# A change to a kernel

A Trainium2 kernel in raw Bass. Each change is traced through the code before it is run; then its result is given, and at the end why.

## The inputs

The reference program's inputs, by name, type and shape:

~~~text
x: float32 [8192, 32]
src: int32 [262144]
dst: int32 [262144]
edge_attr_32: float32 [262144, 32]
edge_attr_4: float32 [262144, 4]
edge_type_64: int32 [262144]
edge_weight: float32 [262144]
L0_gnn_weight: float32 [64, 32, 32]
L3_gnn_W1: float32 [32, 64]
L3_gnn_b1: float32 [64]
L3_gnn_W2: float32 [64, 256]
L3_gnn_b2: float32 [256]
L3_gnn_si_w0: float32 [8, 8]
L3_gnn_si_w1: float32 [8, 8]
~~~

## The kernel

This version passes the check below. Parts that the changes do not touch are left out, as marked.

~~~python
from contextlib import ExitStack
import concourse.bass as bass
from concourse import mybir
P = 128
F = 32
TILES = 16
CHUNK = TILES * P
SLOTS = 4
GROUP = 4
MUL = 8
HALF = 1024
SLOT = 64
LANES = 4
SAMPLE = 4
STEP = 32
# ... lines 16 to 22 stand in the diff
ACT = mybir.ActivationFunctionType
F32 = mybir.dt.float32
# ... lines 25 to 27 left out
AX = mybir.AxisListType
# ... lines 29 to 32 left out
WN = 4 * MUL * MUL
# ... lines 34 to 44 left out
def build(nc, x, src, dst, edge_attr_32, edge_attr_4, edge_type_64, edge_weight, L0_gnn_weight,
          L3_gnn_W1, L3_gnn_b1, L3_gnn_W2, L3_gnn_b2, L3_gnn_si_w0, L3_gnn_si_w1, out):
    NODES = x.shape[0]
    EDGES = src.shape[0]
    RELS = L0_gnn_weight.shape[0]
    BLOCKS = NODES // P
    CHUNKS = EDGES // CHUNK
    COLS = CHUNKS * TILES
    ROUNDS = CHUNKS // SLOTS
    KT = COLS // P
    HIS = NODES // P
# ... lines 56 to 60 left out
    with ExitStack() as ctx:
        def sb(name, shape, dt=F32):
            return ctx.enter_context(nc.sbuf_tensor(name, shape, dt))
        def sem(name):
            return ctx.enter_context(nc.semaphore(name))
# ... lines 66 to 78 left out
        key_i = sb("key_i", [P, COLS], I32)
# ... lines 80 to 100 left out
        ident = sb("ident", [P, P])
# ... lines 102 to 108 left out
        idx = sb("idx", [P, SLOTS, TILES], I32)
# ... lines 110 to 126 left out
        found_row = sb("found_row", [1, P + 2])
        found_col = sb("found_col", [P, 1])
# ... lines 129 to 141 left out
        csr = cut((BLOCKS + 2) * SLOT * 2).bitcast(I32).rearrange("p (b k w) -> p b k w", k=SLOT, w=2)
        stage_w = [cut(HIS * STRIP_D).rearrange("p (h d) -> p h d", d=STRIP_D) for _ in range(2)]
        stage_c = [cut(HIS * STRIP_D // 2).bitcast(F16).rearrange("p (h d) -> p h d", d=STRIP_D) for _ in range(2)]
        half_cols = HALF_D * (P + 4 * HIS) // 2
        half_at = [table_out[:, :, :].rearrange("p a b -> p (a b)")[:, 0:half_cols], cut(half_cols)]
        assert taken[0] == ARENA - 2 * TILES * P
        def half_part(h, at, width):
# ... lines 149 to 156 stand in the diff
        step_lo = [a[:, 0:STEP * P // 2].bitcast(BF16).rearrange("p (g c j) -> p g c j", g=STEP // LANES, j=LANES)
                   for a in step_at]
        step_hi = [a[:, STEP * P // 2:].bitcast(BF16).rearrange("p (g c j) -> p g c j", g=STEP // LANES, j=LANES)
# ... lines 160 to 163 left out
        taken[0] = (BLOCKS + 2) * SLOT * 2
# ... lines 165 to 207 left out
        psum = ctx.enter_context(nc.psum_tensor("psum", [P, 8, 512], F32))
# ... lines 209 to 212 left out
        bank_slot = psum[:, 6, :]
# ... lines 214 to 237 left out
        slot_freed = sem("slot_freed")
# ... lines 239 to 242 left out
        idx_in = [sem(f"idx_in_{s}") for s in range(SLOTS)]
# ... lines 244 to 250 left out
        first_ready = sem("first_ready")
        packed = sem("packed")
# ... lines 253 to 264 stand in the diff
        c_stored = [sem("c_stored_0"), sem("c_stored_1")]
        found_ready = sem("found_ready")
        found_turned = sem("found_turned")
# ... lines 268 to 293 left out
        q_ready = sem("q_ready")
        half_a = sem("half_a")
        half_v = sem("half_v")
        folds = sem("folds")
        msg_ready = sem("msg_ready")
# ... lines 299 to 308 left out
        def numbers_at(eng, ap, least, most):
            return nc.values_load_multi_w_load_instructions(
                ap, [eng.engine], min_val=least, max_val=most,
                skip_runtime_bounds_check_because="worked out on the chip within these bounds")[1]
        def blocks_of(eng, c):
            return numbers_at(eng, meta[0:1, bass.ds(c, 1), :].rearrange("a c k -> a (c k)"), 0, BLOCKS)
        def is_dense(eng):
            return numbers_at(eng, dense_ok[0:1, 0:1], 0, 1)[0]
# ... lines 317 to 322 stand in the diff
            by_lane = lambda a: a.rearrange("(p e) -> p e", p=P)
            sp.dma_start(x_lin, x.rearrange("(p b) f -> p b f", p=P)).then_inc(x_lin_in, 16)
            sp.dma_start(dst_c, by_lane(dst)).then_inc(dst_c_in, 16)
            sp.dma_start(src_c, by_lane(src)).then_inc(edges_c, 16)
            sp.dma_start(w_c, by_lane(edge_weight.bitcast(I32))).then_inc(edges_c, 16)
            sp.dma_start(cols3_of(dst_i), edge_cols(dst)).then_inc(loaded, 16)
            sp.dma_start(cols3_of(src_i), edge_cols(src)).then_inc(loaded, 16)
            sp.dma_start(cols3(key_i), edge_cols(edge_type_64)).then_inc(loaded, 16)
            sp.dma_start(xn[:, :, :], node_rows(x)).then_inc(x_loaded, 16)
            sp.wait_ge(packed, 3)
            sp.dma_start(records[0:EDGES, :].rearrange("(p e) w -> p e w", p=P), rec).then_inc(records_out, 16)
            sp.dma_start(records[EDGES:, :], pad[:, :].bitcast(I32)).then_inc(records_out, 16)
            sp.wait_ge(zeroed, 1)
            for q in range(4):
                sp.dma_start(w1[F * q:F * q + F, 0:HID], L3_gnn_W1).then_inc(w3_loaded, 16)
                sp.dma_start(w_self[F * q:F * q + MUL, 0:MUL], L3_gnn_si_w0).then_inc(w3_loaded, 16)
                for m in range(3):
                    sp.dma_start(w_self[F * q + MUL + m:F * q + F:3, MUL + m:F:3], L3_gnn_si_w1, allow_slow_non_contiguous=True
                                 ).then_inc(w3_loaded, 16)
            sp.dma_start(bias1[0:HID, :], L3_gnn_b1.rearrange("(h a) -> h a", a=1)).then_inc(w3_loaded, 16)
            sp.dma_start(w2_raw[0:HID, :], L3_gnn_W2).then_inc(w3_loaded, 16)
# ... lines 344 to 359 stand in the diff
                                         ).then_inc(edges_in[s], 16)
                            sp.dma_start(sh[:, s, :, :].rearrange("p j f -> p (j f)"),
# ... lines 362 to 368 stand in the diff
                for k in range(2):
                    sp.wait_ge(stored[k], 16 * (CHUNKS // 2))
            def load_strips(l):
                matrix, his = ((adj, SUPER), (counts, 2 * SUPER))[l - 1]
                parts = HIS // his
                for n in range(SUPERS * parts):
                    strip, part_hi = n // parts, n % parts
                    if n >= LOADS:
                        sp.wait_ge(strip_used[l - 1], n - LOADS + 1)
                    elif l == 2:
                        sp.wait_ge(strip_used[0], SUPERS * SUPER - LOADS + n + 1)
# ... lines 380 to 389 left out
            with sp.Else():
                strips_stored(w_stored)
                strips_stored(c_stored)
                sp.dma_start(cols3_of(weight), edge_cols(edge_weight)).then_inc(weight_in, 16)
# ... lines 394 to 397 left out
        def _(pool):
# ... lines 399 to 402 left out
            pool.iota(dst_of[:, :], [[P, BLOCKS + 2]], base=0, channel_multiplier=1).then_inc(iota_done, 1)
            pool.wait_ge(first_ready, 1)
            pool.wait_ge(records_out, 32)
            for b in range(BLOCKS):
                pool.indirect_dma_start(
                    csr[:, b, :, :].rearrange("p k w -> p (k w)"), None, records,
                    bass.IndirectOffsetOnAxis(ap=first_at[:, b:b + 1], axis=0)).then_inc(csr_in, 16)
            for k in range(2):
                pool.wait_ge(table_stored[k], 16 * (BLOCKS // TABLE_GROUP))
            due = [pool.alloc_register(f"idx_due_{s}") for s in range(SLOTS)]
            for s in range(SLOTS):
                pool.reg_mov(due[s], 16)
# ... lines 415 to 422 stand in the diff
                            pool.indirect_dma_start(
                                gathered[:, s, j, :], None, rows[l],
                                bass.IndirectOffsetOnAxis(ap=idx[:, s, j:j + 1], axis=0),
# ... lines 426 to 434 left out
        def _(act):
# ... lines 436 to 440 left out
            for k in range(4):
                act.wait_ge(x_turned, k + 1)
                act.copy(table_xT[:, 512 * k:512 * k + 512], psum[:, 4 + k, :]).then_inc(xT_ready, 1)
# ... lines 444 to 468 left out
            def onehots(l, c, s):
                act.wait_ge(windows_done[l], c + 1)
                for j in range(TILES):
                    a = act.activation(onehot[:, s % 2, j, :], iota1[:, :], ACT.Square, scale=-1.0,
                                       bias=key_all[:, bass.ds(c * TILES + j, 1)])
# ... lines 474 to 479 left out
            act.reg_mov(squares, 1)
            def strip_rows(c, s, due, stored):
# ... lines 482 to 507 stand in the diff
            dense = is_dense(act)
            def strip_sums(l, parts):
                for n in range(SUPERS):
# ... lines 511 to 514 left out
                    for q in range(2):
                        a = act.copy(
                            strip_sum[0:lanes].rearrange("p (q a s d) -> p q a s d", q=2, a=2, s=SLOTS)[:, q],
# ... lines 518 to 524 stand in the diff
                strip_sums(1, HIS // SUPER)
            with act.Else():
# ... lines 527 to 529 left out
            with act.If(dense):
                strip_sums(2, HIS // (2 * SUPER))
# ... lines 532 to 538 stand in the diff
                act.wait_ge(x_turned, g + 5)
                act.wait_ge(self_made, g + 1)
                act.copy(group_xT[:, :], bank_t[:, 0:P]).then_inc(xT_ready, 1)
            def hidden_units(c, s):
                act.wait_ge(edges_turned, c + 1)
                act.wait_ge(hidden_made, c * GROUP + 1)
                act.copy(edge_T[:, :], bank_t).then_inc(edge_T_ready, 1)
# ... lines 546 to 562 left out
                    scale_rows(c + 1, (s + 1) % SLOTS, it if s + 1 < SLOTS else it + 1)
                onehots(3, c, s)
# ... lines 565 to 571 stand in the diff
                beside(CHUNKS - SLOTS + s, s, ROUNDS - 1, following=s + 1 < SLOTS)
            normalise(3)
            act.wait_ge(rows_out[3], 16)
        @block.tensor
        def _(pe):
# ... lines 577 to 584 left out
            def table_group(g):
                for n in range(4):
                    for h in range(2):
# ... lines 588 to 590 left out
                        for q in (2 * h, 2 * h + 1):
                            mm = pe.matmul(psum[:, q, :], table_xT[F * q:F * q + F, P * g:P * g + P],
                                           rel_w[F * q:F * q + F, 512 * n:512 * n + 512],
                                           start=True, stop=True, tile_position=(F * q, 0))
                        mm.then_inc(table_mm, 1)
# ... lines 596 to 599 left out
            def turn_ranges():
                pe.wait_ge(setup, SETUP_MINMAX)
                pe.transpose(psum[:, 5, 0:P], dst_min[:, :], ident[:, :]).then_inc(turned, 1)
                pe.transpose(psum[:, 6, 0:P], dst_max[:, :], ident[:, :]).then_inc(turned, 1)
                pe.wait_ge(setup, SETUP_COL)
                pe.transpose(psum[0:1, 5, 0:P], col_min[:, 0:1], ident[:, :]).then_inc(turned, 1)
                pe.transpose(psum[0:1, 6, 0:P], col_min[:, 1:2], ident[:, :]).then_inc(turned, 1)
                pe.wait_ge(setup, SETUP_ROW)
                pe.matmul(psum[:, 5, 0:P], ones[:, :], row_min[0:1, 0, :], start=True, stop=True).then_inc(turned, 1)
            def count_step(m):
                pe.wait_ge(step_ready, m + 1)
                for u in range(STEP):
                    mm = pe.matmul(psum[:, 7, 0:HIS], step_lo[m % 2][:, u // LANES, :, u % LANES],
                                   step_hi[m % 2][:, u // LANES, :, u % LANES],
                                   start=(m == 0 and u == 0), stop=(m == STEPS - 1 and u == STEP - 1))
                mm.then_inc(step_used, 1)
            def sum_before():
                pe.wait_ge(hist, 1)
                pe.matmul(psum[0:HIS, 4, 0:1], sums[:, :], one_col[:, :], start=True, stop=True).then_inc(prefix, 1)
# ... lines 619 to 633 left out
            def scatter(l, s, tiles):
                for j in tiles:
                    message = msg[:, s % 2, j, :] if l == 3 else gathered[:, s, j, :]
                    mm = pe.matmul(bank_s[:, 0:message.shape[-1]], onehot[:, s % 2, j, :], message,
                                   start=(j == 0), stop=(j == TILES - 1))
                return mm
            extras = pe.alloc_register("pe_extras")
            pe.reg_mov(extras, 0)
# ... lines 642 to 648 stand in the diff
                        scatter(l, s, range(TILES)).then_inc(extra["scattered"], 1)
                        pe.wait_ge(extra["added"], n + 1)
                        pe.reg_add(extras, extras, 1)
            def scatter_chunk(l, c, s, rows_due):
                pe.wait_ge(rows_in[l][s], rows_due)
                if l == 1:
                    pe.wait_ge(weighted, c + 1)
                pe.wait_ge(onehot_ready[l], c + 1)
# ... lines 657 to 720 stand in the diff
            def dense_strips(l, his):
                parts = HIS // his
                lanes = P if l == 1 else 3 * F
                banks = 2 * l - 2
                def turn_strip(n):
# ... lines 726 to 728 left out
                    for q in range(4):
                        mm = pe.matmul(psum[:, 4 + banks + n % 2, F * q:F * q + F], strip_sum[0:lanes, P * q:P * q + P],
                                       stack[0:lanes, :], start=True, stop=True)
                    mm.then_inc(strip_turned[l - 1], 1)
                for n in range(SUPERS):
                    if n >= 2:
                        pe.wait_ge(strip_out[l - 1], n - 1)
                    for m in range(parts):
# ... lines 737 to 741 left out
                        for k in range(his):
                            hi = his * m + k
                            if l == 1:
                                g = hi % 4
                                mm = pe.matmul(psum[F * g:F * g + F, banks + n % 2, :].rearrange("p (s d) -> p s d", d=STRIP_D),
                                               xn[:, hi, :], by_hi[:, k, :, :], start=(hi < 4), stop=(hi >= HIS - 4),
                                               tile_position=(0, F * g))
                            else:
                                mm = pe.matmul(psum[0:lanes, banks + n % 2, :].rearrange("p (s d) -> p s d", d=STRIP_D),
                                               x_parts[:, hi, :, :].rearrange("p k f -> p (k f)"), by_hi[:, k, :, :],
                                               start=(hi == 0), stop=(hi == HIS - 1))
                        mm.then_inc(strip_used[l - 1], 1)
# ... lines 754 to 766 left out
                dense_strips(2, 2 * SUPER)
# ... lines 768 to 774 stand in the diff
                pe.wait_ge(xT_ready, g + 5)
                pe.wait_ge(self_added, g + 1)
                for q in range(4):
                    mm = pe.matmul(psum[:, q, 0:F], group_xT[F * q:F * q + F, :], w_self[F * q:F * q + F, :],
                                   start=True, stop=True, tile_position=(F * q, 0))
                mm.then_inc(self_made, 1)
            pe.wait_ge(self_added, BLOCKS // 4 + 1)
# ... lines 782 to 789 left out
            def hidden_units(c):
                pe.wait_ge(edge_T_ready, c + 2)
                for q in range(GROUP):
                    pe.wait_ge(hidden_ready, c * GROUP + (q + 1))
                    pe.matmul(bank_h[q % 2][0:HID + 1, :], w1[F * q:F * q + F, :], edge_T[F * q:F * q + F, :],
                              start=True, stop=True, tile_position=(F * q, 0)).then_inc(hidden_made, 1)
            def edge_weights(c, s, g):
# ... lines 797 to 799 left out
                for q in range(GROUP):
                    mm = pe.matmul(pair[g % 2][:, WN * q:WN * q + WN], hidden[:, s % 2, q, P * g:P * g + P], w2[:, :],
                                   start=True, stop=True)
                mm.then_inc(w_made, 1)
            def chunk3(c, s, it, prev=True, following=True):
                if following:
                    turn_edges(c + 1, (s + 1) % SLOTS, it if s + 1 < SLOTS else it + 1)
                for g in range(GROUP):
# ... lines 808 to 810 left out
                    if prev and g >= 1:
                        if g == 1:
                            pe.wait_ge(onehot_ready[3], c)
                            pe.wait_ge(msg_ready, c * GROUP + 1)
                            pe.wait_ge(added[3], c)
                        mm = scatter(3, (s - 1) % SLOTS, (range(5), range(5, 11), range(11, TILES))[g - 1])
                if prev:
                    mm.then_inc(scattered[3], 1)
                    scatter_extra(3, c - 1, (s - 1) % SLOTS)
            turn_edges(0, 0, 0)
# ... lines 821 to 827 stand in the diff
                chunk3(CHUNKS - SLOTS + s, s, ROUNDS - 1, following=s + 1 < SLOTS)
            pe.wait_ge(onehot_ready[3], CHUNKS)
            pe.wait_ge(msg_ready, CHUNKS * GROUP + 1)
            pe.wait_ge(added[3], CHUNKS)
            scatter(3, SLOTS - 1, range(TILES)).then_inc(scattered[3], 1)
            scatter_extra(3, CHUNKS - 1, SLOTS - 1)
        @block.vector
        def _(dve):
            chain = [0]
            def link(ins):
                chain[0] += 1
                ins.then_inc(setup, 1)
                dve.wait_ge(setup, chain[0])
# ... lines 841 to 844 left out
            dve.memset(bias1[:, :], 1.0)
# ... lines 846 to 852 stand in the diff
            link(dve.tensor_copy(iota1[:, :], iota_i[:, :]))
            link(dve.tensor_copy(part[:, :], part_i[:, :]))
            link(dve.tensor_scalar(part1[:, :], part[:, :], 1.0, None, ALU.add))
            dve.tensor_scalar(ident[:, :], iota1[:, :], part1[:, 0:1], None, ALU.is_equal).then_inc(ident_done, 1)
            made = [0]
            def pack_link(ins):
                made[0] += 1
                ins.then_inc(csr_setup, 1)
                dve.wait_ge(csr_setup, made[0])
# ... lines 862 to 895 left out
            dve.scalar_tensor_tensor(key_i[:, :], src_i, float(RELS), key_i[:, :], ALU.mult,
                                     ALU.add).then_inc(keys_ready, 1)
# ... lines 898 to 944 left out
            def normalise(l):
# ... lines 946 to 961 left out
                dve.tensor_reduce(st1[:, :], sq[:, :, :], AX.X, ALU.add).then_inc(std_done, 1)
# ... lines 963 to 966 left out
            dve.wait_ge(table_mm, 2 * BLOCKS)
            link(dve.memset(acc[:, :, :], 0.0))
            def slots_made(ins, due):
                ins.then_inc(slots, 1)
                dve.wait_ge(slots, due)
# ... lines 972 to 985 left out
            def take_slots(turn, due):
                dve.wait_ge(slots_turned, turn)
                w_slot = bank_slot[:, 2 * P:3 * P]
                slots_made(dve.tensor_copy(slot_T[:, 0, :], bank_slot[:, 0:P]), due(1))
                slots_made(dve.tensor_copy(slot_T[:, 1, :], bank_slot[:, P:2 * P]), due(2))
                slots_made(dve.tensor_copy(slot_T[:, 2, :], w_slot), due(3))
                slots_made(dve.tensor_tensor(slot_w[:, 0, :], w_slot, slot_T[:, 2, :], ALU.subtract), due(4))
                slots_made(dve.tensor_copy(slot_T[:, 3, :], slot_w[:, 0, :]), due(5))
                slots_made(dve.tensor_tensor(slot_w[:, 1, :], slot_w[:, 0, :], slot_T[:, 3, :], ALU.subtract), due(6))
                slots_made(dve.tensor_copy(slot_T[:, 4, :], slot_w[:, 1, :]), due(7))
            def half_strip(s, h, due, made):
                wide = lambda k, n: slot_T[:, k, 32 * s + HALF_D * h:32 * s + HALF_D * h + HALF_D].rearrange(
# ... lines 998 to 1004 stand in the diff
                                  ALU.is_equal).then_inc(half_ready, 1)
                dve.tensor_tensor(oh_hi[h], over(iota_hi, HIS), wide(1, HIS), ALU.is_equal).then_inc(hi_made, 1)
                dve.wait_ge(hi_made, made)
                for x in range(3):
                    last = dve.tensor_tensor(oh_w[h][x], oh_hi[h], wide(2 + x, HIS), ALU.mult)
                last.then_inc(half_ready, 1)
# ... lines 1011 to 1018 left out
            def add_window(l, b0, c, before, fold, folded_sem, done):
                if l == 3:
# ... lines 1021 to 1025 left out
                    dve.wait_ge(fold, before + 1)
                    dve.tensor_tensor(folded[:, MUL:F], folded_q[:, :], bank_s[:, MA:MQ], ALU.add
                                      ).then_inc(folded_sem, 1)
                    dve.wait_ge(folded_sem, before + 1)
# ... lines 1030 to 1034 left out
            def add_chunk(l, c, s):
                first_block, second_block, end_block = blocks_of(dve, c)
# ... lines 1037 to 1039 left out
                with dve.If(second_block < end_block):
                    cols = bass.ds(c * TILES, TILES)
                    dve.wait_ge(added[l], c + 2)
# ... lines 1043 to 1049 stand in the diff
                        dve.tensor_scalar(window[:, :], window[:, :], float(P), None, ALU.add
                                          ).then_inc(extra["moved"], 1)
# ... lines 1052 to 1055 left out
                        dve.tensor_scalar(mod1[:, :], mod_out[:, :], 1.0, None, ALU.add).then_inc(extra["mod1"], 1)
# ... lines 1057 to 1073 left out
                        if l < 3:
                            dve.sem_inc(extra["fold"], 1)
                            dve.sem_inc(extra["folded"], 1)
                        dve.wait_ge(extra["added"], n + 1)
                        dve.reg_add(extras, extras, 1)
                if l < 3:
                    dve.sem_inc(slot_freed, 1)
                dve.sem_inc(windows_done[l], 1)
            def scatter_layer(l):
                def weigh(c, s, rows_due):
                    dve.wait_ge(rows_in[l][s], rows_due)
# ... lines 1085 to 1124 stand in the diff
            link(dve.tensor_scalar(found_row[:, 1:2], found_row[:, 0:1], float(EDGES), None, ALU.is_equal))
            dve.tensor_copy(dense_ok[:, :], found_row[:, 1:2]).then_inc(dense_known, 1)
            normalise(0)
            def take_strips(l):
                for n in range(SUPERS):
                    dve.wait_ge(strip_turned[l - 1], n + 1)
                    dve.tensor_copy(acc[:, 4 * n:4 * n + 4, :].rearrange("p b f -> p (b f)"),
                                    psum[:, 2 + 2 * l + n % 2, 0:P]).then_inc(strip_added[l - 1], 1)
                dve.wait_ge(strip_added[l - 1], SUPERS)
                dve.sem_inc(slot_freed, CHUNKS)
# ... lines 1135 to 1143 left out
            with dve.If(dense):
                dve.wait_ge(x_ready, 2)
                link(dve.tensor_copy(x_parts[:, :, 0, :], xn[:, :, :]))
                link(dve.tensor_tensor(rest, xn[:, :, :], x_parts[:, :, 0, :], ALU.subtract))
                link(dve.tensor_copy(x_parts[:, :, 1, :], rest))
                link(dve.tensor_tensor(rest, rest, x_parts[:, :, 1, :], ALU.subtract))
                dve.tensor_copy(x_parts[:, :, 2, :], rest).then_inc(parts_ready, 1)
                take_strips(2)
            with dve.Else():
                scatter_layer(2)
# ... lines 1154 to 1160 stand in the diff
            def messages(c, s, it):
                dve.wait_ge(rows_in[3][s], it * (16 * TILES) + 16 * TILES)
# ... lines 1163 to 1169 left out
                dve.tensor_reduce(zs[:, :, 0:MUL], cprod[:, :, :, :], AX.X, ALU.add).then_inc(c_ready, 1)
                dve.wait_ge(c_ready, c + 1)
                dve.wait_ge(z_scaled, c + 1)
                for g in range(GROUP):
# ... lines 1174 to 1179 left out
                    dve.wait_ge(q_ready, group + 1)
                    dve.tensor_tensor(prod_q[:, :, :, :], split(w[:, :, A_END:Q_END], MUL),
                                      over_o(gathered[:, s, tiles, 0:MUL], MUL), ALU.mult).then_inc(pq_ready, 1)
                    dve.wait_ge(half_a, group + 1)
                    dve.tensor_tensor(prod_a[:, :, :, :], split(w[:, :, 0:A_END], 2 * MUL),
                                      over_o(zs[:, tiles, 0:2 * MUL], 2 * MUL), ALU.mult).then_inc(a_ready, 1)
                    dve.wait_ge(half_v, group + 1)
# ... lines 1187 to 1193 left out
                    dve.wait_ge(msg_ready, group + 1)
                    dve.tensor_reduce(q_sum[:, :, :], prod_q[:, :, :, :], AX.X, ALU.add).then_inc(q_ready, 1)
                    dve.wait_ge(a_ready, group + 1)
                    dve.tensor_tensor(split(to[:, :, 0:MA], MUL), prod_a[:, :, :, 0:MUL], prod_a[:, :, :, MUL:],
                                      ALU.add).then_inc(half_a, 1)
                    dve.wait_ge(pair_free, group + 3)
                    half = prod_v[:, :, :, :, :].rearrange("p j m o i -> p j (m o) i")
                    dve.tensor_tensor(split(to[:, :, MQ:MSG], 4), half[:, :, :, 0:4], half[:, :, :, 4:8], ALU.add
                                      ).then_inc(half_v, 1)
                    dve.wait_ge(q_ready, group + 2)
                    dve.tensor_tensor(split(to[:, :, MA:MQ], 3),
                                      q_sum[:, :, :].unsqueeze(3).to_broadcast([P, GROUP, MUL, 3]),
                                      sh1[:, tiles].unsqueeze(2).to_broadcast([P, GROUP, MUL, 3]), ALU.mult
                                      ).then_inc(msg_ready, 1)
            def release(c):
                dve.wait_ge(msg_ready, c * GROUP + (GROUP + 1))
                dve.sem_inc(z_free, 1)
                dve.sem_inc(slot_freed, 1)
            messages(0, 0, 0)
            release(0)
            for s in range(1, SLOTS):
# ... lines 1215 to 1221 stand in the diff
                    release(it * SLOTS + s)
            add_chunk(3, CHUNKS - 1, SLOTS - 1)
            dve.wait_ge(added[3], CHUNKS + 1)
# ... lines 1225 to 1241 left out
~~~

## The check

Each version is built for the chip and then run in the instruction-level simulator with its race detector on. The run must end, and the outputs must be finite and agree with the reference within bounds. A version can fail by a data race, a semaphore race, a deadlock, NaN or inf, wrong values, a read of memory that it has not written, or a refusal by the build. The simulator fills memory that was never written with NaN and refuses most reads of bytes that still belong to an earlier tile.

## Change 1, to the kernel above

~~~diff
--- before.py
+++ after.py
@@ -16,7 +16,8 @@
 BITS = 13
 STRIP_D = 64
 HALF_D = 16
-GROUP_D = 8
+GROUP_D = 4
+GROUPS = 8
 SUPER = 8
 LOADS = 6
 ALU = mybir.AluOpType
@@ -149,8 +150,10 @@
             a = half_at[h][:, at * HALF_D // 2:(at + width) * HALF_D // 2].bitcast(BF16)
             return a.rearrange("p (g c j) -> p g c j", g=HALF_D // LANES, j=LANES)
         oh_lo = [half_at[h][:, 0:HALF_D * P // 2].bitcast(BF16).rearrange("p (d c) -> p d c", c=P) for h in range(2)]
-        oh_hi = [half_part(h, P, HIS) for h in range(2)]
-        oh_w = [[half_part(h, P + HIS * (x + 1), HIS) for x in range(3)] for h in range(2)]
+        oh_both = [half_part(h, P, 2 * HIS) for h in range(2)]
+        oh_hi = [a[:, :, HIS:2 * HIS, :] for a in oh_both]
+        oh_w = [[oh_both[h][:, :, 0:HIS, :], half_part(h, P + 2 * HIS, HIS), half_part(h, P + 3 * HIS, HIS)]
+                for h in range(2)]
         taken[0] = 0
         step_cols = STEP * (P + HIS) // 2
         step_at = [cut(step_cols) for _ in range(2)]
@@ -253,12 +256,12 @@
         records_out = sem("records_out")
         csr_in = sem("csr_in")
         slots = sem("slots")
+        turn_due = sem("turn_due")
         slots_turned = sem("slots_turned")
         slot_sums = sem("slot_sums")
         half_ready = sem("half_ready")
         hi_made = sem("hi_made")
-        w_strip = sem("w_strip")
-        c_strip = sem("c_strip")
+        strip_made = sem("strip_made")
         w_out = sem("w_out")
         c_out = sem("c_out")
         w_stored = [sem("w_stored_0"), sem("w_stored_1")]
@@ -317,6 +320,8 @@
         SLOT_LINKS, TAKE_LINKS = 8, 7
         def load_slot(l, n):
             return (n + (0 if l == 1 else SUPERS * SUPER)) % LOADS
+        def looped(eng, first, end):
+            return nc.Fori(first, end, engines=bass.OrderedEngineSet([eng.engine]), hint_back_edge=True)
         block = ctx.enter_context(nc.Block())
         @block.sync
         def _(sp):
@@ -344,16 +349,12 @@
             sp.dma_start(w2_raw[HID:HID + 1, :], L3_gnn_b2.rearrange("(a n) -> a n", a=1)).then_inc(w3_loaded, 16)
             src_cols = edge_cols(src)
             def stage(l):
-                with sp.Fori(0, ROUNDS) as it:
+                with looped(sp, 0, ROUNDS) as it:
                     for s in range(SLOTS):
                         c = it * SLOTS + s
                         sp.wait_ge(slot_freed, it * SLOTS + (l * CHUNKS + s + 1))
-                        if l == 0:
-                            sp.dma_start(idx[:, s, :], key_i[:, bass.ds(it * (SLOTS * TILES) + s * TILES, TILES)]
-                                         ).then_inc(idx_in[s], 16)
-                        else:
-                            sp.dma_start(idx[:, s, :], src_cols[:, bass.ds(c, 1), :].rearrange("p c j -> p (c j)")
-                                         ).then_inc(idx_in[s], 16)
+                        sp.dma_start(idx[:, s, :], src_cols[:, bass.ds(c, 1), :].rearrange("p c j -> p (c j)")
+                                     ).then_inc(idx_in[s], 16)
                         if l == 3:
                             sp.dma_start(edge_in[:, s, :, :].rearrange("p j f -> p (j f)"),
                                          edge_rows[bass.ds(c, 1), :, :].rearrange("c p k -> p (c k)")
@@ -362,7 +363,10 @@
                                          sh_rows[bass.ds(c, 1), :, :].rearrange("c p k -> p (c k)")
                                          ).then_inc(edges_in[s], 16)
             sp.wait_ge(keys_ready, 1)
-            stage(0)
+            with looped(sp, 0, CHUNKS // 2) as it:
+                for s in range(2):
+                    sp.wait_ge(slot_freed, it * 2 + (s + SLOTS - 1))
+                    sp.dma_start(idx[:, s, :], key_i[:, bass.ds(it * (2 * TILES) + s * TILES, TILES)]).then_inc(idx_in[s], 16)
             sp.wait_ge(dense_known, 1)
             dense = is_dense(sp)
             def strips_stored(stored):
@@ -415,8 +419,9 @@
             def gather(l):
                 if l >= 1:
                     pool.wait_ge(rows_out[l - 1], 16)
-                with pool.Fori(0, ROUNDS) as it:
-                    for s in range(SLOTS):
+                slots_used = 2 if l == 0 else SLOTS
+                with looped(pool, 0, CHUNKS // slots_used) as it:
+                    for s in range(slots_used):
                         pool.wait_ge(idx_in[s], pool.snap(due[s]))
                         pool.reg_add(due[s], due[s], 16)
                         for j in range(TILES):
@@ -482,26 +487,25 @@
                 if stored is not None:
                     act.wait_ge(w_stored[s % 2], stored)
                     act.wait_ge(c_stored[s % 2], stored)
-                for n in range(4):
+                for n in range(GROUPS):
                     at = GROUP_D * n
                     w_to = stage_w[s % 2].rearrange("p h (a d) -> p a h d", a=2)[:, :, :, at:at + GROUP_D]
                     c_to = stage_c[s % 2].rearrange("p h (a d) -> p a h d", a=2)[:, :, :, at:at + GROUP_D]
-                    made = lambda bank: psum[:, bank:bank + 2, :].rearrange("p a (d h) -> p a h d", h=HIS)
-                    act.wait_ge(w_strip, due(n + 1))
-                    act.copy(w_to, made(2 * (n % 2))).then_inc(w_out, 1)
-                    act.wait_ge(c_strip, due(n + 1))
-                    act.copy(c_to, made(4)).then_inc(c_out, 1)
-                act.wait_ge(w_out, due(4 + 2))
+                    made = psum[:, 2 * (n % 2):2 * (n % 2) + 2, :].rearrange("p a (d k h) -> p k a h d", k=2, h=HIS)
+                    act.wait_ge(strip_made, due(n + 1))
+                    act.copy(w_to, made[:, 0]).then_inc(w_out, 1)
+                    act.copy(c_to, made[:, 1]).then_inc(c_out, 1)
+                act.wait_ge(w_out, due(GROUPS + 2))
                 act.dma_start(adj[bass.ds(c, 1)].rearrange("a p h d -> p (a h) d"), stage_w[s % 2]).then_inc(w_stored[s % 2], 16)
-                act.wait_ge(c_out, due(4 + 1))
+                act.wait_ge(c_out, due(GROUPS + 2))
                 act.dma_start(counts[bass.ds(c, 1)].rearrange("a p h d -> p (a h) d"), stage_c[s % 2]).then_inc(c_stored[s % 2], 16)
             for k in range(2):
                 act.wait_ge(table_stored[k], 16 * (BLOCKS // TABLE_GROUP))
             for s in range(SLOTS):
-                strip_rows(s, s, lambda n: 4 * s + n, 16 * (s // 2) if s >= 2 else None)
-            with act.Fori(1, ROUNDS) as it:
+                strip_rows(s, s, lambda n: GROUPS * s + n, 16 * (s // 2) if s >= 2 else None)
+            with looped(act, 1, ROUNDS) as it:
                 for s in range(SLOTS):
-                    strip_rows(it * SLOTS + s, s, lambda n: it * (4 * SLOTS) + (4 * s + n),
+                    strip_rows(it * SLOTS + s, s, lambda n: it * (GROUPS * SLOTS) + (GROUPS * s + n),
                                it * (8 * SLOTS) + 16 * (s // 2))
             normalise(0)
             act.wait_ge(dense_known, 1)
@@ -518,7 +522,7 @@
                             psum[0:lanes, 2 * l - 2 + n % 2, :].rearrange("p (q s a d) -> p q a s d", q=2, a=2, s=SLOTS)[:, q])
                     a.then_inc(strip_out[l - 1], 1)
             def gathered_onehots(l):
-                with act.Fori(0, ROUNDS) as it:
+                with looped(act, 0, ROUNDS) as it:
                     for s in range(SLOTS):
                         onehots(l, it * SLOTS + s, s)
             with act.If(dense):
@@ -532,7 +536,7 @@
             with act.Else():
                 gathered_onehots(2)
             normalise(2)
-            with act.Fori(0, BLOCKS // 4) as g:
+            with looped(act, 0, BLOCKS // 4) as g:
                 act.wait_ge(x_turned, g + 4)
                 act.copy(group_x[:, :], xn[:, bass.ds(g * 4, 4), :].rearrange("p b f -> p (b f)")
                          ).then_inc(x_staged, 1)
@@ -565,7 +569,7 @@
             act.wait_ge(w3_ready, 1)
             hidden_units(0, 0)
             scale_rows(0, 0, 0)
-            with act.Fori(0, ROUNDS - 1) as it:
+            with looped(act, 0, ROUNDS - 1) as it:
                 for s in range(SLOTS):
                     beside(it * SLOTS + s, s, it)
             for s in range(SLOTS):
@@ -642,7 +646,7 @@
             def scatter_extra(l, c, s):
                 _, second_block, end_block = blocks_of(pe, c)
                 with pe.If(second_block < end_block):
-                    with pe.Fori(second_block, end_block):
+                    with looped(pe, second_block, end_block):
                         n = pe.snap(extras)
                         pe.wait_ge(extra["onehot"], n + 1)
                         pe.wait_ge(added[l], c + 2)
@@ -657,64 +661,50 @@
                 pe.wait_ge(added[l], c + 1)
                 scatter(l, s, range(TILES)).then_inc(scattered[l], 1)
             def turn_slots(due):
-                pe.wait_ge(slots, due)
+                pe.wait_ge(turn_due, due)
                 for k in range(3):
                     t = pe.transpose(bank_slot[:, P * k:P * k + P],
                                      slot_f[:, k, :, :].rearrange("p a k -> p (a k)"), ident[:, :])
                 t.then_inc(slots_turned, 1)
-            def strip_half(s, h, due):
-                pe.wait_ge(half_ready, due(2 * h + 2))
-                for n in range(2 * h, 2 * h + 2):
+            def strip_half(h, due, ready):
+                pe.wait_ge(half_ready, ready(2 * h + 2))
+                for n in range(4 * h, 4 * h + 4):
                     r = n % 2
                     pe.wait_ge(w_out, due(n + 1))
+                    pe.wait_ge(c_out, due(n + 1))
                     for i in range(GROUP_D):
-                        u = GROUP_D * r + i
+                        u = GROUP_D * (n - 4 * h) + i
                         g, j = u // LANES, u % LANES
                         for x in range(3):
                             for a in range(2):
                                 rows_of = slice(SLOT * a, SLOT * a + SLOT)
-                                mm = pe.matmul(psum[:, 2 * r + a, HIS * i:HIS * i + HIS], oh_lo[h][rows_of, u, :],
-                                               oh_w[h][x][rows_of, g, :, j], start=(i == 0 and x == 0),
-                                               stop=(i == GROUP_D - 1 and x == 2), tile_position=(SLOT * a, 0),
-                                               skip_group_check=True)
-                    mm.then_inc(w_strip, 1)
-                    pe.wait_ge(c_out, due(n + 1))
-                    for i in range(GROUP_D):
-                        u = GROUP_D * r + i
-                        g, j = u // LANES, u % LANES
-                        for a in range(2):
-                            rows_of = slice(SLOT * a, SLOT * a + SLOT)
-                            mm = pe.matmul(psum[:, 4 + a, HIS * i:HIS * i + HIS], oh_lo[h][rows_of, u, :],
-                                           oh_hi[h][rows_of, g, :, j], start=(i == 0), stop=(i == GROUP_D - 1),
-                                           tile_position=(SLOT * a, 0), skip_group_check=True)
-                    mm.then_inc(c_strip, 1)
-            turn_slots(SLOT_LINKS)
-            for s in range(SLOTS):
-                due = lambda n: 4 * s + n
-                if s > 0:
-                    scatter_chunk(0, s - 1, s - 1, 16 * TILES)
-                strip_half(s, 0, due)
-                if s > 0:
-                    scatter_extra(0, s - 1, s - 1)
-                strip_half(s, 1, due)
-                if s == 1:
-                    turn_slots(SLOT_LINKS * 2 + TAKE_LINKS)
-            with pe.Fori(1, ROUNDS) as it:
-                for s in range(SLOTS):
-                    due = lambda n: it * (4 * SLOTS) + (4 * s + n)
-                    scatter_chunk(0, it * SLOTS + (s - 1), (s - 1) % SLOTS,
-                                  it * (16 * TILES) + 16 * TILES if s > 0 else it * (16 * TILES))
-                    strip_half(s, 0, due)
-                    scatter_extra(0, it * SLOTS + (s - 1), (s - 1) % SLOTS)
-                    strip_half(s, 1, due)
-                    if s == 1:
-                        turn_slots(it * (SLOT_LINKS + TAKE_LINKS) + (SLOT_LINKS * 2 + TAKE_LINKS))
-            scatter_chunk(0, CHUNKS - 1, SLOTS - 1, 16 * TILES * ROUNDS)
-            scatter_extra(0, CHUNKS - 1, SLOTS - 1)
+                                both = oh_both[h] if x == 0 else oh_w[h][x]
+                                mm = pe.matmul(psum[:, 2 * r + a, 2 * HIS * i:2 * HIS * i + both.shape[2]],
+                                               oh_lo[h][rows_of, u, :], both[rows_of, g, :, j],
+                                               start=(i == 0 and x == 0), stop=(i == GROUP_D - 1 and x == 2),
+                                               tile_position=(SLOT * a, 0), skip_group_check=True)
+                    mm.then_inc(strip_made, 1)
+            def strip_chunk(c, s, due, ready, rows_due):
+                if rows_due is not None:
+                    scatter_chunk(0, c - 1, 1 - s, rows_due)
+                strip_half(0, due, ready)
+                if rows_due is not None:
+                    scatter_extra(0, c - 1, 1 - s)
+                strip_half(1, due, ready)
+            turn_slots(1)
+            for c in range(2):
+                strip_chunk(c, c, lambda n: GROUPS * c + n, lambda n: 4 * c + n, 16 * TILES if c > 0 else None)
+            with looped(pe, 1, CHUNKS // 2) as it:
+                turn_slots(it + 1)
+                for s in range(2):
+                    strip_chunk(it * 2 + s, s, lambda n: it * (2 * GROUPS) + (GROUPS * s + n),
+                                lambda n: it * 8 + (4 * s + n), it * (16 * TILES) + 16 * TILES * s)
+            scatter_chunk(0, CHUNKS - 1, 1, 16 * TILES * (CHUNKS // 2))
+            scatter_extra(0, CHUNKS - 1, 1)
             pe.wait_ge(found_ready, 1)
             pe.transpose(psum[0:1, 0, 0:P], found_col[:, :], ident[:, :]).then_inc(found_turned, 1)
             def scatter_layer(l):
-                with pe.Fori(0, ROUNDS) as it:
+                with looped(pe, 0, ROUNDS) as it:
                     for s in range(SLOTS):
                         scatter_chunk(l, it * SLOTS + s, s, it * (16 * TILES) + 16 * TILES)
                         scatter_extra(l, it * SLOTS + s, s)
@@ -768,7 +758,7 @@
             with pe.Else():
                 scatter_layer(2)
             pe.wait_ge(w3_ready, 1)
-            with pe.Fori(0, BLOCKS // 4) as g:
+            with looped(pe, 0, BLOCKS // 4) as g:
                 pe.wait_ge(x_staged, g + 1)
                 pe.wait_ge(xT_ready, g + 4)
                 pe.transpose(bank_t[:, 0:P], group_x[:, :], ident[:, :]).then_inc(x_turned, 1)
@@ -821,7 +811,7 @@
             hidden_units(0)
             for s in range(SLOTS):
                 chunk3(s, s, 0, prev=s > 0)
-            with pe.Fori(1, ROUNDS - 1) as it:
+            with looped(pe, 1, ROUNDS - 1) as it:
                 for s in range(SLOTS):
                     chunk3(it * SLOTS + s, s, it)
             for s in range(SLOTS):
@@ -846,7 +836,7 @@
             dve.memset(w_self[:, :], 0.0).then_inc(zeroed, 1)
             for start, n in ((slot_freed, SLOTS), (z_free, 2), (pair_free, 2), (hidden_ready, 2), (hidden_made, 1),
                              (edge_T_ready, 1), (self_made, 1), (self_added, 1), (w_made, 2 * GROUP),
-                             (msg_ready, 1), (q_ready, 1), (half_a, 1), (half_v, 1), (w_out, 2), (c_out, 1),
+                             (msg_ready, 1), (q_ready, 1), (half_a, 1), (half_v, 1), (w_out, 2), (c_out, 2),
                              *((a, 1) for a in added), *((w, 2) for w in windows_done)):
                 dve.sem_inc(start, n)
             dve.wait_ge(iota_done, 4)
@@ -998,7 +988,7 @@
                     "p (g j) -> p g j", j=LANES).unsqueeze(2).to_broadcast([P, HALF_D // LANES, n, LANES])
                 over = lambda a, n: a.unsqueeze(1).to_broadcast([P, HALF_D // LANES, n, LANES])
                 if due is not None:
-                    dve.wait_ge(c_strip, due)
+                    dve.wait_ge(strip_made, due)
                 first_d = 32 * s + HALF_D * h
                 dve.tensor_tensor(oh_lo[h], iota_c[:, :].unsqueeze(1).to_broadcast([P, HALF_D, P]),
                                   slot_T[:, 0, first_d:first_d + HALF_D].unsqueeze(2).to_broadcast([P, HALF_D, P]),
@@ -1043,7 +1033,7 @@
                     dve.tensor_copy(window[:, :], base[:, bass.ds(c, 1)]).then_inc(extra["window"], 1)
                     dve.reg_add(extra_chunks, extra_chunks, 1)
                     nth = dve.snap(extra_chunks)
-                    with dve.Fori(second_block, end_block) as b0:
+                    with looped(dve, second_block, end_block) as b0:
                         n = dve.snap(extras)
                         dve.wait_ge(extra["window"], nth)
                         dve.tensor_copy(mod_i[:, :], dst_f[:, cols]).then_inc(extra["whole"], 1)
@@ -1085,40 +1075,46 @@
                     dve.tensor_tensor(gathered[:, s, :, :], gathered[:, s, :, :],
                                       weight[:, bass.ds(c * TILES, TILES)].unsqueeze(2).to_broadcast([P, TILES, F]),
                                       ALU.mult).then_inc(weighted, 1)
-                with dve.Fori(0, ROUNDS) as it:
+                with looped(dve, 0, ROUNDS) as it:
                     for s in range(SLOTS):
                         if l == 1:
                             weigh(it * SLOTS + s, s, it * (16 * TILES) + 16 * TILES)
                         add_chunk(l, it * SLOTS + s, s)
                 dve.wait_ge(added[l], CHUNKS + 1)
             def strip_chunk(c, s, due, made, before=True):
-                half_strip(s, 0, due(-2) if before else None, made(1))
+                half_strip(s, 0, due(-4) if before else None, made(1))
                 if before:
-                    add_chunk(0, c - 1, (s - 1) % SLOTS)
+                    add_chunk(0, c - 1, (s - 1) % 2)
                 chunk_onehot(c, s)
                 half_strip(s, 1, due(0) if before else None, made(2))
             dve.wait_ge(csr_in, 16 * BLOCKS)
             prepare_slots(0, lambda n: n)
+            dve.sem_inc(turn_due, 1)
             take_slots(1, lambda n: SLOT_LINKS + n)
             for k in range(2):
                 dve.wait_ge(table_stored[k], 16 * (BLOCKS // TABLE_GROUP))
             dve.wait_ge(records_out, 32)
             for s in range(SLOTS):
-                strip_chunk(s, s, lambda n: 4 * s + n, lambda n: 2 * s + n, before=s > 0)
+                strip_chunk(s, s, lambda n: GROUPS * s + n, lambda n: 2 * s + n, before=s > 0)
                 if s == 1:
                     prepare_slots(1, lambda n: SLOT_LINKS + TAKE_LINKS + n)
+                    dve.sem_inc(turn_due, 1)
             take_slots(2, lambda n: SLOT_LINKS * 2 + TAKE_LINKS + n)
-            with dve.Fori(1, ROUNDS) as it:
+            dve.sem_inc(turn_due, 1)
+            with looped(dve, 1, ROUNDS) as it:
                 slot_due = lambda n: it * (SLOT_LINKS + TAKE_LINKS) + (SLOT_LINKS + TAKE_LINKS + n)
                 for s in range(SLOTS):
-                    strip_chunk(it * SLOTS + s, s, lambda n: it * (4 * SLOTS) + (4 * s + n),
+                    strip_chunk(it * SLOTS + s, s, lambda n: it * (GROUPS * SLOTS) + (GROUPS * s + n),
                                 lambda n: it * (2 * SLOTS) + (2 * s + n))
                     if s == 1:
+                        dve.wait_ge(slots_turned, it * 2 + 1)
                         prepare_slots(it + 1, slot_due)
-                take_slots(it + 2, lambda n: slot_due(SLOT_LINKS + n))
-            add_chunk(0, CHUNKS - 1, SLOTS - 1)
+                        dve.sem_inc(turn_due, 1)
+                take_slots(it * 2 + 2, lambda n: slot_due(SLOT_LINKS + n))
+                dve.sem_inc(turn_due, 1)
+            add_chunk(0, CHUNKS - 1, 1)
             dve.wait_ge(added[0], CHUNKS + 1)
-            dve.wait_ge(c_strip, 4 * CHUNKS)
+            dve.wait_ge(strip_made, GROUPS * CHUNKS)
             dve.tensor_reduce(found_col[:, :], found[:, 0:ROUNDS], AX.X, ALU.add).then_inc(found_ready, 1)
             dve.wait_ge(found_turned, 1)
             link(dve.tensor_reduce(found_row[:, 0:1], psum[0:1, 0, 0:P], AX.X, ALU.add))
@@ -1154,7 +1150,7 @@
                 dve.sem_inc(setup, 4)
             normalise(2)
             link(dve.memset(acc[:, BLOCKS:, :], 0.0))
-            with dve.Fori(0, BLOCKS // 4) as g:
+            with looped(dve, 0, BLOCKS // 4) as g:
                 dve.wait_ge(self_made, g + 2)
                 dve.tensor_scalar(acc[:, bass.ds(g * 4, 4), :], psum[:, 0:4, 0:F], SI_SCALE / ALPHA, None,
                                   ALU.mult).then_inc(self_added, 1)
@@ -1215,7 +1211,7 @@
                 messages(s, s, 0)
                 add_chunk(3, s - 1, s - 1)
                 release(s)
-            with dve.Fori(1, ROUNDS) as it:
+            with looped(dve, 1, ROUNDS) as it:
                 for s in range(SLOTS):
                     messages(it * SLOTS + s, s, it)
                     add_chunk(3, it * SLOTS + (s - 1), (s - 1) % SLOTS)
~~~

### Trace

1. The hunks, in order.
   - Constants: `GROUP_D` 8 to 4, `GROUPS = 8`.
   - SBUF views: `oh_both` holds `oh_w[h][0]` then `oh_hi`.
   - Semaphores: `turn_due` is new, `strip_made` replaces `w_strip` and `c_strip`.
   - `looped` wraps `nc.Fori` for one engine.
   - SP: layer 0 loads `idx` into slots 0 and 1 only.
   - Pool: layer 0 gathers into two slots.
   - ACT: `strip_rows` copies both results from banks 0-3; banks 4-5 drop out.
   - PE: `turn_slots(turn_due)`, combined matmuls, a loop of two chunks, loop wrappers.
   - DVE: `c_out` starts at 2, new due values, an extra wait on `slots_turned`, `turn_due` increments.

2. Shapes. The old `"p a (d h)"` over 512 columns with 8 d values gives HIS = 64. The new `"p a (d k h)"` with k=2, h=64 gives d=4 = `GROUP_D`. `oh_both` spans P..P+2·HIS, and the other two parts end at P+4·HIS, which is exactly `half_cols`. `both.shape[2]` is 128 for x=0 and 64 otherwise; with i=3 the output is 384..511, inside one bank. The first 64 columns are weight part 0 and the next 64 are counts, matching `made[:, 0]` and `made[:, 1]`. The layout holds.

3. Does accumulation survive? `start=(i == 0 and x == 0)` clears the bits of bank 2r+a. At i=0, x=0 writes columns 0-127, and x=1,2 add to 0-63. At i=1, x=0 has no start, its bits are clear, so it overwrites 128-255. The Trainium skill's PSUM page states this rule: flagless matmuls overwrite where the bit is clear and add where it is set. The two row tiles use different banks. Index u = 4(n-4h)+i runs 0..15 per half. Sums are right.

4. Are the halves protected on DVE? Each half is four groups. Chunk 1 half 0 waits `strip_made` ≥ 8-4 = 4, half 1 waits 8. PE waits `half_ready` ≥ 4c+2 and 4c+4; DVE makes two increments per half. In the loop, it=1, s=0 gives 8+2, equal to 4·2+2. `hi_made` still orders the `oh_hi` write before the multiplication that fills the other part of `oh_both`. Closed.

5. Two gather slots. SP waits `slot_freed` ≥ c+3: chunk 0 needs 3, chunk 2 needs 5, met after chunk 0 is added to the initial 4. The last needs CHUNKS+2, met after chunk CHUNKS-3. PE rows: chunk 1 of PE scatters chunk 0, slot 0, at 256; it=1, s=0 scatters chunk 1, slot 1, at 256; s=1 scatters chunk 2, slot 0, at 512; the tail asks 256·CHUNKS/2. Pool's `due[s]` registers count only used slots. Could layer 1 refill slot 0 while CHUNKS-2 is in use, since its wait is only CHUNKS+1? `sp.wait_ge(dense_known, 1)` precedes stage 1, and DVE raises that after all adds. Closed there.

6. Slot turning. T1 waits 1. DVE prepares slots 1 after chunk 1 and raises `turn_due` to 2; T2 runs before PE chunk 2. `take_slots(2)` reads bank 6 with each read awaited, then 3 is raised; T3 repeats the transpose before chunk 4. DVE waits `slots_turned` ≥ 3 before rewriting `slot_f` at it=1, then raises 4; T4 comes before chunk 6; `take_slots(4)`. For the last round PE has made CHUNKS/2 = 2·ROUNDS turns, and DVE asks (ROUNDS-1)·2+2 = 2·ROUNDS. DVE reaches turn 2 needing only scatter 0 and groups of chunk 0, so no cycle forms. Closed.

7. PSUM pairs between PE and ACT. With G = 8c+n, PE waits `w_out` and `c_out` ≥ G+1, both starting at 2. That means copies of groups through G-2 are finished, the previous users of the same pair. ACT waits `strip_made` ≥ G+1. The steady state is safe, and the DMA waits for GROUPS+2 cover all eight copies of a chunk.

8. What happens after the last group? With C = CHUNKS, group 8C-1 has n=7, r=1, banks 2 and 3. Group 8C-2 is in banks 0 and 1. Before the last group PE has waited `w_out`, `c_out` ≥ 8C, which covers copies only through group 8C-3. Then PE runs `scatter_chunk(0, CHUNKS - 1, 1, ...)`, `scatter_extra`, `pe.wait_ge(found_ready, 1)` and `pe.transpose(psum[0:1, 0, 0:P], found_col[:, :], ident[:, :])`, which writes bank 0. Are ACT's two copies of group 8C-2 from bank 0 ordered before that?

9. `found_ready` comes from DVE after `added[0]` ≥ CHUNKS+1 and `strip_made` ≥ 8C. `strip_made` is raised by PE, not ACT. The scatter's printed waits are `rows_in` (Pool DMA), `onehot_ready`, `added`. ACT's printed layer-0 increments are `w_out`, `c_out` and the stored semaphores; SP waits on the stored ones only after `dense_known`. None of them reaches PE or DVE here. DVE's left-out lines in `chunk_onehot` and `add_chunk` cannot be checked.

10. Was this edge present earlier? The old count path waited `c_out` ≥ G+1 with an initial 1, so before its last count matmuls PE had seen the count copy of the previous group. ACT issued that after the weight copy of the same group, from banks 0 and 1, and the skill states ScalarE is strict FIFO. So bank 0 was drained before the transpose. Raising the start to 2 and moving counts into banks 0-3 removes the edge.

11. How close in time? ACT has four 512-element copies to do after the last two groups, while PE does 24 matmuls, a 16-tile scatter and a round trip through DVE. The copies normally finish first, so values would probably be right. The ordering is nevertheless absent: ACT reads `psum[:, 0:2, ...]`, partition 0, columns 0-127 included, and PE writes those columns. The skill also makes same bank and quadrant use by two engines a collision.

12. Remaining places. The `looped` calls keep their bounds and engine. ACT's copy operands have three free dimensions and legal PSUM reads. No further fault appears.

13. Weighing: wrong values, deadlock and unwritten reads all close. The one open place is the `found_col` transpose into bank 0 against ACT's final copies of group 8C-2. It lacks an order on every schedule, so a detector that follows ordering should report it. The forecast is a data race, with some doubt for left-out lines.

Verdict before the run: it fails with a data race (chance of passing: 23 in 100).

### Result

The version failed with a data race.

~~~text
PsumBankConflict: PSUM bank conflict (core 0): PE WRITE(psum) and the earlier Activation READ(psum) both use PSUM bank 0, partitions 0-31, and nothing orders them: the earlier instruction is Activation instruction #2468 and engine PE is only synchronized with Activation instructions through #2466.
Prior Instruction I-2364 : ACT TensorCopy out=[dt.float16@arena_set+37400:[[55808, 128], [32, 2], [64, 64], [1, 4]]] in=[dt.float32@psum_set+64:[[4096, 128], [512, 2], [1, 64], [128, 4]]]  update:S[c_out]++1
Current Instruction I-6580 :  PE Matmult wait:S[found_ready]>=1 out=[dt.float32@psum_set:[[4096, 1], [1, 128]]] in=[dt.float32@ident_set:[[128, 128], [1, 128]], dt.float32@found_col_set:[[1, 128], [1, 1]]] start_tensor_calc=True stop_tensor_calc=True is_transpose=True tile_size=(128, 32) tile_position=(0, 0)  update:S[found_turned]++1
~~~

## Trying a fix

Steps 8 to 10 found this. Instruction #2468, I-2364, reads `psum_set+64` and raises `c_out`: the counts copy of group 8C-2. I-6580 is the `found_col` transpose into bank 0. PE needs final waits on `w_out` and `c_out`; placed there, they also cover later users of banks 0-3.

~~~diff
--- before.py
+++ after.py
@@ -702,4 +702,6 @@
             scatter_chunk(0, CHUNKS - 1, 1, 16 * TILES * (CHUNKS // 2))
             scatter_extra(0, CHUNKS - 1, 1)
+            pe.wait_ge(w_out, GROUPS * CHUNKS + 2)
+            pe.wait_ge(c_out, GROUPS * CHUNKS + 2)
             pe.wait_ge(found_ready, 1)
             pe.transpose(psum[0:1, 0, 0:P], found_col[:, :], ident[:, :]).then_inc(found_turned, 1)
~~~

Both semaphores start at 2 and rise once per group, so GROUPS * CHUNKS + 2 means that every strip copy has finished. ACT's last copies need only `strip_made`, which PE has already raised, and stage stores already issued, so no cycle forms. No memory is added. The remaining risk is a second fault hidden behind this one, perhaps on a left-out line, since the run stopped here; the printed code shows none. Chance of passing: 87 in 100.

The patched version passed the check.

The run confirms that final waits by PE on both copy counts order this pair; it did not test each wait alone, and the patched version was not run on a chip. The patch cures the fault. For bank 0, GROUPS * CHUNKS + 1 would do; the extra count also covers banks 2-3, which this transpose does not touch. DVE could instead take the waits before it raises `found_ready`. The group 8C-2 is recounted, not printed in the message.

## Why change 1 failed

The deciding rule, in the message and in the Trainium skill's PSUM page, is order per bank and 32-partition quadrant. A semaphore that PE itself raises proves about ACT only what PE had already waited for, even when it comes back through DVE.

The passing kernel started `c_out` at 1, so its last wait on it reached one group further, and ACT's strict FIFO order carried the weight copy along.

On a chip an overlap would be a real collision; whether the timing overlaps is not run.

The trace in hindsight. The forecast was right. Steps 8 to 10 decided it, and the patched version, which adds only the two waits, passed. Step 12 is false in "The `looped` calls keep their bounds": PE's layer 0 loop went from `pe.Fori(1, ROUNDS)` to `looped(pe, 1, CHUNKS // 2)`, whose end is 2·ROUNDS, and the layer 0 loops of SP and Pool likewise went from an end of ROUNDS to `CHUNKS // 2`. That does not touch the fault. Step 9 left open what `chunk_onehot` and `add_chunk` hide; the message settles that nothing there orders the pair. Step 11's "The copies normally finish first" is a guess about timing that no run shows.

To carry over. When PSUM results are merged into fewer banks and a free-count semaphore starts higher, recount which copies the last wait proves done. Then check every later access to those banks by a different engine, such as a one-off transpose after the loop.
